# Two layers of cross-attention and expert feed-forward over short token sequences

A Trainium2 kernel in raw Bass, and a series of changes to it. Each change is traced through the code, then its result is given.

The kernel gives each engine its own instruction block and orders the blocks only by semaphores. The sync engine streams the context and expert weights into SBUF slots, and the tensor engine transposes and multiplies into eight PSUM banks, which the scalar and vector engines empty. In the attention stage a loop runs over eight pairs: `turn` transposes context pieces into banks 3 to 6, `score` fills banks 0 to 2, and the exponentials are transposed into banks 3 to 5, copied to `probsT` and multiplied with the context slots. Some semaphores are seeded by `pe.sem_inc` before a loop, so that the first trip finds its buffers free. In the expert stage `h_done`, `silu_done` and `hT_ready` pass `bank[2 * h]` and `silu[h]` between the tensor, scalar and vector engines.

## The inputs

The reference program's inputs, by name, type and shape:

~~~text
x: float32 [16, 56, 512]
ctx_4096: float32 [16, 1500, 512]
L0_xattn_conv_w: float32 [1, 2, 7]
L0_xattn_bn_gamma: float32 [1]
L0_xattn_bn_beta: float32 [1]
L0_ffn_router_w: float32 [512, 16]
L0_ffn_router_b: float32 [16]
L0_ffn_router_bias: float32 [16]
L0_ffn_ew1: float32 [16, 512, 128]
L0_ffn_eb1: float32 [16, 128]
L0_ffn_ew2: float32 [16, 512, 128]
L0_ffn_eb2: float32 [16, 128]
L0_ffn_ew3: float32 [16, 128, 512]
L0_ffn_eb3: float32 [16, 512]
L0_ffn_sw1: float32 [512, 256]
L0_ffn_sb1: float32 [256]
L0_ffn_sw2: float32 [512, 256]
L0_ffn_sb2: float32 [256]
L0_ffn_sw3: float32 [256, 512]
L0_ffn_sb3: float32 [512]
L1_xattn_Wq: float32 [512, 512]
L1_xattn_bq: float32 [512]
L1_xattn_Wk: float32 [512, 512]
L1_xattn_bk: float32 [512]
L1_ffn_W_base: float32 [512, 512]
L1_ffn_b_base: float32 [512]
L1_ffn_W_gate: float32 [8, 512]
L1_ffn_W_thr: float32 [512]
L1_ffn_b_thr: float32 [1]
L1_ffn_A_w: float32 [8, 16, 512]
L1_ffn_B_w: float32 [8, 512, 16]
~~~

## The kernel

This version passes the check below. Parts that the changes do not touch are left out, as marked.

~~~python
from contextlib import ExitStack
import concourse.bass as bass
from concourse import mybir
F32 = mybir.dt.float32
I32 = mybir.dt.int32
ALU = mybir.AluOpType
ACT = mybir.ActivationFunctionType
AX = mybir.AxisListType
P = 128
BIG = 3.0e38
EPS = 1e-5
class Chain:
    def __init__(self, eng, sem, base=0):
        self.eng, self.sem, self.base, self.n = eng, sem, base, 0
    def step(self, ins):
        self.n += 1
        return ins.then_inc(self.sem, 1)
    def settle(self):
        self.eng.wait_ge(self.sem, self.base + self.n)
    def link(self, ins):
        self.step(ins)
        self.settle()
def bass_xattn_ffn_layers(nc, A, out):
    x_dram, ctx_dram = A["x"], A["ctx_4096"]
    B, C, D = x_dram.shape
    S = ctx_dram.shape[1]
    KD = D // P
    SP = 125
    SJ = S // SP
    SG = SJ // 4
    GW = 4 * SP
    R = 64
    T = B // 2
    TOK = B * R
    TOPK = 34
    NS = 40
    E, INTER = A["L0_ffn_ew1"].shape[0], A["L0_ffn_ew1"].shape[2]
    ES = E + 2
    GR = 4
    E1, RK = A["L1_ffn_A_w"].shape[0], A["L1_ffn_A_w"].shape[1]
    SCALE = float(D) ** -0.5
    ctx = ExitStack()
    with ctx:
        def sb(name, shape, dt=F32):
            return ctx.enter_context(nc.sbuf_tensor(name, shape, dt))
        def sem(name):
            return ctx.enter_context(nc.semaphore(name))
        PS = [ctx.enter_context(nc.psum_tensor(f"bank{i}", [P, 512], F32)) for i in range(3, 8)]
        PS3 = ctx.enter_context(nc.psum_tensor("banks012", [P, 3, 512], F32))
# ... lines 50 to 55 left out
        big = sb("big", [P, 4 * SJ * D])
        slot = [big[:, s * SJ * D:(s + 1) * SJ * D].rearrange("p (j d) -> p j d", j=SJ) for s in range(4)]
        ctxT = [big[:, 2 * SJ * D + s * KD * S:2 * SJ * D + (s + 1) * KD * S].rearrange("p (k s) -> p k s", k=KD)
                for s in range(2)]
# ... lines 60 to 71 left out
        FT = [work[:, 2000 * s:2000 * s + 2000].rearrange("p (k n) -> p k n", k=KD) for s in range(2)]
# ... lines 73 to 113 left out
        sm = sb("sm", [P, 8])
        lg = sb("lg", [P, T, E])
        lg2 = sb("lg2", [P, T, E])
        tv = sb("tv", [P, T, 4])
        gm = sb("gm", [P, T, GR])
        gq, gq2 = (pair2[:, n:n + T * GR * GR].rearrange("p (t e) -> p t e", t=T) for n in (0, 512))
        gate = sb("gate", [P, T, ES])
        am = sb("am", [P, 8])
        names = """wait_over act_over zeroed bias_loaded x_loaded const_loaded w_loaded ctx_loaded slot_free tp_done tp_evac ctxT_free
            ln_var ln_root ln_ready lnT_done lnT_evac pre_done pre_evac ph1 conv_in bn_a bn_b bn_c sig_in sig_out
            attT delta_ready delta_done delta_added router_done gates_ready gateT_done gateT_evac
            y0_done y_added wexp_loaded wexp_used h_done silu_done hT_ready y_done dve_ln dve_p1 dve_conv
            dve_rt dve_moe dve_at dve_fin pool_bias cslot_loaded cslot_free q_done q_evac q_ring qbk_done qbk_ready
            ft_done ft_act ft_dve s_done neg_bias exp_done pt_done pt_evac o_done o_added gl_done exp9 w_ready
            h9_done hw_ready hwT_done hwT_evac fin_done fin_added stored pre_dve pre_cc logits_exp ft_free1""".split()
        s = {n: sem(n) for n in names}
        ctx_loaded = [sem(f"ctx_loaded{n}") for n in range(2)]
        cslot_loaded = [sem(f"cslot_loaded{n}") for n in range(4)]
        wexp_loaded = [sem(f"wexp_loaded{n}") for n in range(2)]
        def pairs_hw(t):
            return pair2[:, t * P:(t + 1) * P]
        block = ctx.enter_context(nc.Block())
        @block.sync
        def _(sp):
            sp.wait_ge(s["zeroed"], 1)
            for j in range(2):
                sp.dma_start(xnat[R * j:R * j + C, :, :],
                             x_dram.rearrange("(t j) c d -> j c t d", j=2)[j]).then_inc(s["x_loaded"], 16)
            sp.dma_start(ident[:, :], A["ident"]).then_inc(s["const_loaded"], 16)
            sp.dma_start(pathmean[:, :], A["pathmean"]).then_inc(s["const_loaded"], 16)
            sp.dma_start(lower[:, :], A["lower"]).then_inc(s["const_loaded"], 16)
            sp.dma_start(reset[:, :], A["reset"]).then_inc(s["const_loaded"], 16)
            with sp.Fori(0, T) as i:
                for p in range(2):
                    sp.wait_ge(s["slot_free"], 2 * i + p + 1)
                    sp.dma_start(slot[p][0:SP], ctx_dram[2 * i + p].rearrange("(j p) d -> p j d", p=SP)).then_inc(ctx_loaded[p], 16)
            def expert_load(n, sl, e=None, h=None):
                sp.wait_ge(s["wexp_used"], n + 1)
                if h is None:
                    w1, w2, w3d = A["L0_ffn_ew1"][e], A["L0_ffn_ew2"][e], A["L0_ffn_ew3"][e]
                else:
                    c = slice(h * INTER, (h + 1) * INTER)
                    w1, w2, w3d = A["L0_ffn_sw1"][:, c], A["L0_ffn_sw2"][:, c], A["L0_ffn_sw3"][c, :]
                sp.dma_start(w12[sl][:, 0], w1.rearrange("(k p) n -> p k n", p=P)).then_inc(wexp_loaded[sl], 16)
                sp.dma_start(w12[sl][:, 1], w2.rearrange("(k p) n -> p k n", p=P)).then_inc(wexp_loaded[sl], 16)
                sp.dma_start(w3[sl], w3d).then_inc(wexp_loaded[sl], 16)
            sp.wait_ge(s["pre_evac"], PRE_ACT)
            for m, v in enumerate((A["L0_ffn_sb3"], A["L1_ffn_b_base"])):
                sp.dma_start(bias_bc[:, m, :], v.rearrange("(a n) -> a n", a=1).broadcast_to([P, D])).then_inc(s["bias_loaded"], 16)
            for h in range(2):
                expert_load(h, h, h=h)
            with sp.Fori(0, E // 2) as i:
                for p in range(2):
                    expert_load(2 * i + p + 2, p, e=2 * i + p)
            sp.wait_ge(s["ph1"], B)
            with sp.Fori(0, B // 4) as i:
                for p in range(4):
                    sp.wait_ge(s["cslot_free"], 4 * i + p + 1)
                    sp.dma_start(slot[p][0:SP], ctx_dram[4 * i + p].rearrange("(j p) d -> p j d", p=SP)).then_inc(cslot_loaded[p], 16)
            for t in range(T):
                sp.wait_ge(s["fin_added"], t + 1)
                for j in range(2):
                    sp.dma_start(out[2 * t + j], xnat[R * j:R * j + C, t, :]).then_inc(s["stored"], 16)
            sp.wait_ge(s["stored"], 32 * T)
        @block.gpsimd
        def _(pool):
            pool.memset(xnat[:, :, :], 0.0).then_inc(s["zeroed"], 1)
            pool.memset(ones[:, :], 1.0).then_inc(s["zeroed"], 1)
            pool.memset(gate[:, :, E:ES], 1.0).then_inc(s["zeroed"], 1)
            pool.memset(cpad[:, :, :], 0.0).then_inc(s["zeroed"], 1)
            pool.wait_ge(s["lnT_evac"], T)
            pool.memset(crucial, 0.0).then_inc(s["zeroed"], 1)
            pool.wait_ge(s["bias_loaded"], 32)
            for stage, which in ((2, 0), (4, 1)):
                pool.wait_ge(s["ln_ready"], stage * T)
                for t in range(T):
                    pool.tensor_tensor(xnat[:, t, :], xnat[:, t, :], bias_bc[:, which, :], ALU.add).then_inc(s["pool_bias"], 1)
                if which == 0:
                    pool.wait_ge(s["q_evac"], 2 * KD)
                    pool.wait_ge(s["qbk_done"], 1)
                    with pool.Fori(0, T // 2) as i:
                        for p in range(2):
                            pool.wait_ge(s["o_done"], 2 * i + p + 1)
                            pool.tensor_copy(qring[:, p], qT[:, :, bass.ds((2 * i + p) * P, P)]).then_inc(s["q_ring"], 1)
        @block.scalar
        def _(act):
            def load(dst, src):
                act.dma_start(dst, src).then_inc(s["w_loaded"], 16)
            def row(a):
                return a.rearrange("(a n) -> a n", a=1)
            load(wq, A["L1_xattn_Wq"].rearrange("(k p) n -> p k n", p=P))
            load(wk, A["L1_xattn_Wk"].rearrange("(k p) n -> p k n", p=P))
            load(wb, A["L1_ffn_W_base"].rearrange("(k p) n -> p k n", p=P))
            load(aw, A["L1_ffn_A_w"].rearrange("e r d -> (e r) d"))
            for c in range(KD):
                load(bw[:, c, :].rearrange("p (e r) -> p e r", e=E1),
                     A["L1_ffn_B_w"][:, c * P:(c + 1) * P, :].rearrange("e p r -> p e r"))
            load(rw[:, :, :], A["L0_ffn_router_w"].rearrange("(k p) n -> p k n", p=P))
            load(rows12[0:4, :], A["L1_ffn_W_thr"].rearrange("(k p) -> k p", p=P))
            load(rows12[4:8, :], A["L1_xattn_bk"].rearrange("(k p) -> k p", p=P))
            load(rows12[8:12, :], A["L1_xattn_bq"].rearrange("(k p) -> k p", p=P))
            load(gaterows, A["L1_ffn_W_gate"])
            for m in range(2):
                load(b12rows[0:E, m, :], A[f"L0_ffn_eb{m + 1}"])
                load(b12rows[E:ES, m, :], A[f"L0_ffn_sb{m + 1}"].rearrange("(h p) -> h p", p=P))
            load(eb3[:, :], A["L0_ffn_eb3"])
            load(rb_bc[:, 0, :], row(A["L0_ffn_router_b"]).broadcast_to([P, E]))
            load(rb_bc[:, 1, :], row(A["L0_ffn_router_bias"]).broadcast_to([P, E]))
            load(cw_bc[:, 0:14], A["L0_xattn_conv_w"].rearrange("a c k -> a (c k)").broadcast_to([P, 14]))
            load(cw_bc[:, 14:15], row(A["L0_xattn_bn_gamma"]).broadcast_to([P, 1]))
            load(cw_bc[:, 15:16], row(A["L0_xattn_bn_beta"]).broadcast_to([P, 1]))
            load(bthr_bc[:, :], row(A["L1_ffn_b_thr"]).broadcast_to([P, 1]))
            act.sem_inc(s["tp_evac"], 4)
            def ln_root(stage):
                act.wait_ge(s["ln_var"], stage + 1)
                act.activation(lns[:, :], lnv[:, :], ACT.Sqrt).then_inc(s["ln_root"], 1)
            def ln_evac(stage):
                for t in range(T):
                    act.wait_ge(s["lnT_done"], stage * T + t + 1)
                    act.activation(xnT[:, :, t * P:(t + 1) * P],
                                   bank[4 + t % 4].rearrange("p (k n) -> p k n", k=KD), ACT.Copy).then_inc(s["lnT_evac"], 1)
            ln_root(0)
            ln_evac(0)
            n = [0]
            def pre(dst, src):
                act.activation(dst, src, ACT.Copy).then_inc(s["pre_evac"], 1)
            def pre_wait():
                n[0] += 1
                act.wait_ge(s["pre_done"], n[0])
                return bank[4 + (n[0] - 1) % 4]
            b = pre_wait()
            pre(cols12[:, :], b[:, 0:12])
            pre(b12[:, 0, :], b[:, 16:16 + ES])
            pre(b12[:, 1, :], b[:, 48:48 + ES])
            pre(agT[:, :, P:P + E1], b[:, 80:80 + KD * E1].rearrange("p (k n) -> p k n", k=KD))
            pre(agT[:, :, P + E1], b[:, 0:4])
            b = pre_wait()
            pre(agT[:, :, 0:P], b.rearrange("p (k n) -> p k n", k=KD))
            b = pre_wait()
            pre(bT[:, :], b)
            for k in range(KD):
                b = pre_wait()
                pre(wbT[:, k, :], b)
            for k in range(KD):
                b = pre_wait()
                pre(mq[:, k, :], b)
            b = pre_wait()
            pre(uv[:, :, :], b[:, 0:8].rearrange("p (m k) -> p m k", m=2))
            pre(bqk[:, 5:6], b[:, 8:9])
            with act.Fori(0, T) as i:
                for p in range(2):
                    act.wait_ge(s["ctxT_free"], 2 * i + p + 1)
                    for g in range(KD * SG):
                        act.wait_ge(s["tp_done"], (2 * i + p) * KD * SG + g + 1)
                        act.activation(ctxT[p][:, g // SG, (g % SG) * GW:(g % SG + 1) * GW],
                                       bank[g % 4][:, 0:GW], ACT.Copy).then_inc(s["tp_evac"], 1)
            act.wait_ge(s["bn_c"], 1)
            act.activation(sm[:, 4:5], sm[:, 3:4], ACT.Sqrt).then_inc(s["sig_out"], 1)
            act.wait_ge(s["sig_in"], 1)
            act.activation(zc[:, :], zc[:, :], ACT.Sigmoid).then_inc(s["sig_out"], 1)
            ln_root(1)
            ln_evac(1)
            act.wait_ge(s["gates_ready"], 1)
            act.activation(lg2[:, :, :], lg[:, :, :], ACT.Exp).then_inc(s["logits_exp"], 1)
            def expert(n, e):
                for h in range(2):
                    act.wait_ge(s["h_done"], 2 * n + h + 1)
                    act.sem_inc(s["act_over"], 1)
                    act.activation(silu[h], bank[2 * h], ACT.Silu,
                                   bias=b12[:, 0, e]).then_inc(s["silu_done"], 1)
            for h in range(2):
                expert(h, slice(E + h, E + h + 1))
            with act.Fori(0, E // 2) as i:
                for p in range(2):
                    expert(2 * i + p + 2, bass.ds(2 * i + p, 1))
            ln_root(2)
            ln_evac(2)
            for y in range(2 * KD):
                act.wait_ge(s["q_done"], y + 1)
                act.activation(qT[:, y // 2, (y % 2) * 512:(y % 2 + 1) * 512], bank[4 + y % 4], ACT.Identity,
                               bias=uv[:, 1, y // 2:y // 2 + 1]).then_inc(s["q_evac"], 1)
            with act.Fori(0, T // 2) as i:
                for p in range(2):
                    pair = 2 * i + p
                    for g in range(0, 24, 2):
                        act.wait_ge(s["ft_done"], pair * 24 + g + 1)
                        if g >= 8 or g < 8:
                            act.wait_ge(s["s_done"], pair * 6 + g // 4 + 1)
                        act.activation(FT[g // 4 % 2][:, g % 4, :], bank[3 + g % 4][:, 0:GW], ACT.Copy).then_inc(s["ft_act"], 1)
                    act.wait_ge(s["neg_bias"], pair + 1)
                    act.activation(probs.rearrange("p (g n) -> p g n", g=SG), PS3[:, :, 0:GW], ACT.Exp,
                                   bias=am[:, 2:3], scale=SCALE, accum_out=am[:, 3:4]).then_inc(s["exp_done"], 1)
                    for g in range(SG):
                        act.wait_ge(s["pt_done"], pair * SG + g + 1)
                        act.activation(probsT[0:SP, 4 * g:4 * g + 4, :], bank[3 + g][0:SP, :].rearrange("p (j n) -> p j n", j=4),
                                       ACT.Copy).then_inc(s["pt_evac"], 1)
            ln_root(3)
            ln_evac(3)
            act.wait_ge(s["w_ready"], 1)
            act.activation(lg2[:, :, 0:9], lg[:, :, 0:9], ACT.Exp).then_inc(s["exp9"], 1)
            for t in range(2):
                act.wait_ge(s["hwT_done"], t + 1)
                act.activation(hT[:, t * 512:(t + 1) * 512], bank[2 + t], ACT.Copy).then_inc(s["hwT_evac"], 1)
        @block.tensor
        def _(pe):
            pe.sem_inc(s["slot_free"], 2)
            pe.sem_inc(s["wexp_used"], 2)
            pe.sem_inc(s["cslot_free"], 4)
            pe.sem_inc(s["o_done"], 2)
            pe.sem_inc(s["s_done"], 2)
            def mm(o, l, r, first, last):
                return pe.matmul(o, l, r, start=first, stop=last)
            def ln_turn(stage):
                for t in range(T):
                    pe.wait_ge(s["ln_ready"], stage * T + t + 1)
                    if t >= 4:
                        pe.wait_ge(s["lnT_evac"], stage * T + t - 3)
                    for k in range(KD):
                        ins = pe.transpose(bank[4 + t % 4][:, k * P:(k + 1) * P], normed[:, t, k * P:(k + 1) * P], ident[:, :])
                    ins.then_inc(s["lnT_done"], 1)
            pe.wait_ge(s["const_loaded"], 64)
            ln_turn(0)
            n = [0]
            freed = [0, 0, 0, 0]
            def job(evacs, build):
                if n[0] >= 4:
                    pe.wait_ge(s["pre_evac"], freed[n[0] % 4])
                else:
                    pe.wait_ge(s["lnT_evac"], T)
                build(bank[4 + n[0] % 4]).then_inc(s["pre_done"], 1)
                n[0] += 1
                job.total += evacs
                freed[(n[0] - 1) % 4] = job.total
            job.total = 0
            def j_rows(b):
                pe.transpose(b[:, 0:12], rows12, ident[0:12, 0:12])
                for m in range(2):
                    pe.transpose(b[:, 16 + 32 * m:16 + 32 * m + ES], b12rows[:, m, :], ident[0:ES, 0:ES])
                for k in range(KD):
                    ins = pe.transpose(b[:, 80 + k * E1:80 + (k + 1) * E1], gaterows[:, k * P:(k + 1) * P], ident[0:E1, 0:E1])
                return ins
            def j_aw(b):
                for k in range(KD):
                    ins = pe.transpose(b[:, k * P:(k + 1) * P], aw[:, k * P:(k + 1) * P], ident[:, :])
                return ins
            def j_bw(b):
                for c in range(KD):
                    ins = pe.transpose(b[:, c * P:(c + 1) * P], bw[:, c, :], ident[:, :])
                return ins
            def j_wb(k):
                def build(b):
                    for c in range(KD):
                        ins = pe.transpose(b[:, c * P:(c + 1) * P], wb[:, c, k * P:(k + 1) * P], ident[:, :])
                    return ins
                return build
            def j_mq(x):
                def build(b):
                    for k in range(KD):
                        ins = mm(b, wq[:, k, x * P:(x + 1) * P], wk[:, k, :], k == 0, k == KD - 1)
                    return ins
                return build
            def j_uv(b):
                for m, (w, at) in enumerate(((wq, 4), (wk, 8))):
                    for x in range(KD):
                        for k in range(KD):
                            mm(b[:, 4 * m + x:4 * m + x + 1], w[:, k, x * P:(x + 1) * P], cols12[:, at + k:at + k + 1],
                               k == 0, k == KD - 1)
                pe.wait_ge(s["pre_cc"], 1)
                return mm(b[:, 8:9], ones[:, :], bqk[:, 4:5], True, True)
# ... lines 383 to 392 left out
            with pe.Fori(0, T) as i:
                for p in range(2):
                    pe.wait_ge(ctx_loaded[p], (i + 1) * 16)
                    for g in range(KD * SG):
                        pe.wait_ge(s["tp_evac"], (2 * i + p) * KD * SG + g + 1)
                        k = g // SG
                        for q in range(4):
                            ins = pe.transpose(bank[g % 4][:, q * SP:(q + 1) * SP],
                                               slot[p][0:SP, 4 * (g % SG) + q, k * P:(k + 1) * P], ident[0:SP, 0:SP])
                        ins.then_inc(s["tp_done"], 1)
                    pe.wait_ge(s["tp_done"], (2 * i + p + 1) * KD * SG)
                    pe.sem_inc(s["slot_free"], 1)
            pe.wait_ge(s["pre_evac"], PRE_ACT)
            pe.wait_ge(s["conv_in"], 1)
# ... lines 407 to 428 left out
            def expert(n, sl, turn):
                pe.wait_ge(wexp_loaded[sl], turn * 48)
                for h in range(2):
                    if not (isinstance(n, int) and n == 0):
                        pe.wait_ge(s["hT_ready"], 2 * n - 2 + h + 1)
                    for m in range(2):
                        for k in range(KD):
                            ins = mm(bank[2 * h + m], w12[sl][:, m, k, :], xnT[:, k, h * 512:(h + 1) * 512], k == 0, k == KD - 1)
                    ins.then_inc(s["h_done"], 1)
                for t in range(T):
                    if t % 4 == 0:
                        pe.wait_ge(s["hT_ready"], 2 * n + t // 4 + 1)
                    if not (isinstance(n, int) and n == 0 and t < 4):
                        pe.wait_ge(s["y_added"], n * T + t - 3)
                    ins = mm(bank[4 + t % 4], hT[:, t * P:(t + 1) * P], w3[sl], True, True)
                    ins.then_inc(s["y_done"], 1)
                pe.wait_ge(s["y_done"], (n + 1) * T)
                pe.sem_inc(s["wexp_used"], 1)
            pe.wait_ge(s["logits_exp"], 1)
            for h in range(2):
                expert(h, h, 1)
            with pe.Fori(0, E // 2) as i:
                for p in range(2):
                    expert(2 * i + p + 2, p, i + 2)
            for t in range(T):
                pe.wait_ge(s["gates_ready"], 2)
                pe.wait_ge(s["hT_ready"], 2 * ES)
                ins = pe.transpose(bank[t // 4][0:E, (t % 4) * P:(t % 4 + 1) * P], gate[:, t, 0:E], ident[:, :])
            ins.then_inc(s["gateT_done"], 1)
            pe.wait_ge(s["gateT_evac"], 2)
            for t in range(T):
                pe.wait_ge(s["y_added"], ES * T + t - 3)
                mm(bank[4 + t % 4], gateT[:, t * P:(t + 1) * P], eb3[:, :], True, True).then_inc(s["y_done"], 1)
            ln_turn(2)
            pe.wait_ge(s["lnT_evac"], 3 * T)
            for y in range(2 * KD):
                if y >= 4:
                    pe.wait_ge(s["q_evac"], y - 3)
                for k in range(KD):
                    ins = mm(bank[4 + y % 4], mq[:, k, (y // 2) * P:(y // 2 + 1) * P],
                             xnT[:, k, (y % 2) * 512:(y % 2 + 1) * 512], k == 0, k == KD - 1)
                ins.then_inc(s["q_done"], 1)
            for t in range(T):
                for k in range(KD):
                    ins = mm(bank[0][:, t:t + 1], xnT[:, k, t * P:(t + 1) * P], uv[:, 0, k:k + 1], k == 0, k == KD - 1)
            ins.then_inc(s["qbk_done"], 1)
            pe.wait_ge(s["qbk_ready"], 1)
            pe.wait_ge(s["q_evac"], 2 * KD)
            def turn(pair, sl, u):
                g, a = u // 2, u % 2
                for k in range(KD):
                    nn = 4 * u + k
                    w, own = ("ft_act", "ft_dve")[nn % 2], nn // 2
                    pe.wait_ge(s[w], pair * 12 + own + 1)
                    for q in range(4):
                        ins = pe.transpose(bank[3 + nn % 4][:, q * SP:(q + 1) * SP],
                                           slot[sl + a][0:SP, 4 * g + q, k * P:(k + 1) * P], ident[0:SP, 0:SP])
                    ins.then_inc(s["ft_done"], 1)
            def score(pair, p, u):
                g, a = u // 2, u % 2
                pe.wait_ge(s["ft_act"], pair * 12 + 2 * (u + 1) + 2)
                pe.wait_ge(s["ft_dve"], pair * 12 + 2 * (u + 1) + 2)
                for k in range(KD):
                    ins = mm(bank[g][R * a:R * a + R, 0:GW], qring[:, p, k, R * a:R * a + R], FT[u % 2][:, k, :], k == 0, k == KD - 1)
                ins.then_inc(s["s_done"], 1)
            pe.sem_inc(s["ft_act"], 2)
            pe.sem_inc(s["ft_dve"], 2)
            pe.sem_inc(s["exp_done"], 1)
            pe.sem_inc(s["o_added"], 1)
            with pe.Fori(0, T // 2) as i:
                for p in range(2):
                    pair = 2 * i + p
                    for a in range(2):
                        pe.wait_ge(cslot_loaded[2 * p + a], (i + 1) * 16)
                    pe.wait_ge(s["q_ring"], pair + 1)
                    pe.wait_ge(s["pt_evac"], pair * SG)
                    turn(pair, 2 * p, 0)
                    for u in range(6):
                        if u < 5:
                            turn(pair, 2 * p, u + 1)
                        if u == 0:
                            pe.wait_ge(s["exp_done"], pair + 1)
                        score(pair, p, u)
                    pe.wait_ge(s["exp_done"], pair + 2)
                    pe.wait_ge(s["ft_act"], (pair + 1) * 12 + 2)
                    pe.wait_ge(s["ft_dve"], (pair + 1) * 12 + 2)
                    for g in range(SG):
                        for q in range(4):
                            ins = pe.transpose(bank[3 + g][0:SP, q * P:(q + 1) * P], probs[:, (4 * g + q) * SP:(4 * g + q + 1) * SP], ident[:, :])
                        ins.then_inc(s["pt_done"], 1)
                    pe.wait_ge(s["o_added"], pair + 1)
                    pe.wait_ge(s["pt_evac"], (pair + 1) * SG)
                    for j in range(SJ):
                        for a in range(2):
                            ins = mm(bank[7][R * a:R * a + R, :], probsT[0:SP, j, R * a:R * a + R], slot[2 * p + a][0:SP, j, :],
                                     j == 0, j == SJ - 1)
                    ins.then_inc(s["o_done"], 1)
                    pe.wait_ge(s["o_done"], pair + 3)
                    pe.sem_inc(s["cslot_free"], 2)
            ln_turn(3)
            pe.wait_ge(s["lnT_evac"], 4 * T)
            for t in range(T):
                for k in range(KD):
                    ins = mm(bank[0][:, t * 9:(t + 1) * 9], xnT[:, k, t * P:(t + 1) * P], agT[:, k, P:P + 9], k == 0, k == KD - 1)
            ins.then_inc(s["gl_done"], 1)
            for t in range(T):
                for k in range(KD):
                    ins = mm(bank[2 + t // 4][:, (t % 4) * P:(t % 4 + 1) * P], xnT[:, k, t * P:(t + 1) * P], agT[:, k, 0:P], k == 0, k == KD - 1)
                if t % 4 == 3:
                    ins.then_inc(s["h9_done"], 1)
            for t in range(T):
                if t % 4 == 0:
                    pe.wait_ge(s["hw_ready"], t // 4 + 1)
                ins = pe.transpose(bank[2 + t // 4][:, (t % 4) * P:(t % 4 + 1) * P], pairs_hw(t), ident[:, :])
                if t % 4 == 3:
                    ins.then_inc(s["hwT_done"], 1)
            for t in range(T):
                if t >= 4:
                    pe.wait_ge(s["fin_added"], t - 3)
                for k in range(KD):
                    mm(bank[4 + t % 4], xnT[:, k, t * P:(t + 1) * P], wbT[:, k, :], k == 0, False)
                pe.wait_ge(s["hwT_evac"], t // 4 + 1)
                mm(bank[4 + t % 4], hT[:, t * P:(t + 1) * P], bT[:, :], False, True).then_inc(s["fin_done"], 1)
        @block.vector
        def _(dve):
            ln = Chain(dve, s["dve_ln"])
            def layernorm(stage):
                for t in range(T):
                    ln.step(dve.bn_stats(bnst[:, t, :], xnat[:, t, :]))
                ln.settle()
                for t in range(T):
                    ln.step(dve.bn_aggr(bnmv[:, t, :], bnst[:, t, :]))
                ln.settle()
                dve.tensor_scalar(lnv[:, :], bnmv[:, :, 1], EPS, None, ALU.add).then_inc(s["ln_var"], 1)
                dve.wait_ge(s["ln_root"], stage + 1)
                ln.link(dve.reciprocal(lnr[:, :], lns[:, :]))
                for t in range(T):
                    dve.tensor_scalar(normed[:, t, :], xnat[:, t, :], bnmv[:, t, 0:1], lnr[:, t:t + 1],
                                      ALU.subtract, ALU.mult).then_inc(s["ln_ready"], 1)
            dve.sem_inc(s["ctxT_free"], 2)
            dve.wait_ge(s["zeroed"], 2)
            dve.wait_ge(s["x_loaded"], 32)
            layernorm(0)
            pc = Chain(dve, s["pre_dve"])
            dve.wait_ge(s["pre_evac"], 1)
            pc.link(dve.tensor_tensor(bqk[:, 0:KD], cols12[:, 4:8], cols12[:, 8:12], ALU.mult))
            dve.tensor_reduce(bqk[:, 4:5], bqk[:, 0:KD], AX.X, ALU.add).then_inc(s["pre_cc"], 1)
            dve.wait_ge(s["lnT_evac"], T)
            dve.wait_ge(s["zeroed"], 5)
            dve.wait_ge(s["const_loaded"], 64)
            STEPS = 19 + 18
            def bc(ap, n):
                return ap.unsqueeze(2).broadcast_to([P, KD, n])
            with dve.Fori(0, T) as i:
                for p in range(2):
                    b = 2 * i + p
                    ch = Chain(dve, s["dve_p1"], b * PH1_STEPS)
                    dve.wait_ge(s["tp_evac"], (b + 1) * KD * SG + 4)
                    ch.step(dve.tensor_copy(cand[:, :, :], ctxT[p][:, :, 0:C]))
                    for r in range(NS // 8):
                        dve.sem_inc(s["wait_over"], 1)
                        for k in range(KD):
                            ch.step(dve.max(top[:, k, 8 * r:8 * r + 8], ctxT[p][:, k, :]))
                        ch.settle()
                        if r < NS // 8 - 1:
                            dve.sem_inc(s["wait_over"], 1)
                            for k in range(KD):
                                ch.step(dve.match_replace(out=ctxT[p][:, k, :], in_to_replace=top[:, k, 8 * r:8 * r + 8],
                                                          in_values=ctxT[p][:, k, :], imm_value=-BIG))
                            ch.settle()
                    dve.sem_inc(s["ctxT_free"], 1)
                    thr = top[:, :, TOPK - 1]
                    ch.link(dve.tensor_tensor(f2[:, :, 0:TOPK], top[:, :, 0:TOPK], bc(thr, TOPK), ALU.is_gt))
# ... lines 602 to 618 left out
                    assert ch.n == PH1_STEPS, ch.n
                    dve.sem_inc(s["ph1"], 1)
            cv = Chain(dve, s["dve_conv"])
            cv.step(dve.tensor_scalar(st[:, 1, :, 0, :], st[:, 1, :, 0, :], 1.0 / C, float(C / TOPK), ALU.mult, ALU.mult))
            cv.link(dve.tensor_scalar(st[:, 1, :, 1, :], st[:, 1, :, 1, :], 1.0 / C, float(C / (C - TOPK)), ALU.mult, ALU.mult))
            dve.sem_inc(s["conv_in"], 1)
            dve.wait_ge(s["bn_a"], 1)
            turned = bank[4][:, 0:2 * P].rearrange("p (c n) -> p c n", c=2)
# ... lines 627 to 643 left out
            cv.link(dve.bn_aggr(sm[:, 0:2], bnst[:, 0, :]))
            dve.sem_inc(s["bn_b"], 1)
            dve.wait_ge(s["bn_a"], 2)
            cv.link(dve.tensor_tensor(sm[:, 2:3], sm[:, 0:1], bank[5][:, 0:1], ALU.subtract))
            cv.step(dve.tensor_copy(sm[:, 6:7], bank[5][:, 0:1]))
            cv.link(dve.tensor_tensor(sm[:, 2:3], sm[:, 2:3], sm[:, 2:3], ALU.mult))
            cv.link(dve.tensor_tensor(sm[:, 2:3], sm[:, 2:3], sm[:, 1:2], ALU.add))
            dve.sem_inc(s["bn_b"], 1)
            dve.wait_ge(s["bn_a"], 3)
            cv.link(dve.tensor_scalar(sm[:, 3:4], bank[5][:, 1:2], EPS, None, ALU.add))
            dve.sem_inc(s["bn_c"], 1)
            dve.wait_ge(s["sig_out"], 1)
            cv.link(dve.reciprocal(sm[:, 5:6], sm[:, 4:5]))
            cv.link(dve.tensor_scalar(zc[:, :], zc[:, :], sm[:, 6:7], sm[:, 5:6], ALU.subtract, ALU.mult))
            cv.link(dve.tensor_scalar(zc[:, :], zc[:, :], cw_bc[:, 14:15], cw_bc[:, 15:16], ALU.mult, ALU.add))
            cv.link(dve.tensor_scalar(zc[:, :], zc[:, :], 0.0, None, ALU.max))
            dve.sem_inc(s["sig_in"], 1)
            dve.wait_ge(s["attT"], 1)
            cv.link(dve.tensor_copy(attA[:, :], bank[6][:, 0:P]))
            def gates_of(k, path):
                return attA[:, (2 * k + path) * B:(2 * k + path + 1) * B].unsqueeze(2).broadcast_to([P, B, R])
# ... lines 665 to 674 left out
            cv.settle()
            dve.sem_inc(s["delta_ready"], 1)
            for t in range(T):
                dve.wait_ge(s["delta_done"], t + 1)
# ... lines 679 to 684 left out
            def over(ap, n):
                return ap.unsqueeze(2).broadcast_to([P, ap.shape[1], n])
            def per_tile(ap):
                return ap.unsqueeze(1).broadcast_to([P, T, ap.shape[1]])
            rt.link(dve.tensor_tensor(lg[:, :, :], logits, per_tile(rb_bc[:, 0, :]), ALU.add))
            rt.link(dve.tensor_reduce(tv[:, :, 0], lg[:, :, :], AX.X, ALU.max))
            rt.link(dve.tensor_tensor(lg[:, :, :], lg[:, :, :], over(tv[:, :, 0], E), ALU.subtract))
            dve.sem_inc(s["gates_ready"], 1)
            dve.wait_ge(s["logits_exp"], 1)
            rt.link(dve.tensor_reduce(tv[:, :, 1], lg2[:, :, :], AX.X, ALU.add))
# ... lines 695 to 698 left out
            def ranks(v, n, low, q, q2, res):
                for t in range(T):
                    mine = v[:, t, :].unsqueeze(2).broadcast_to([P, n, n])
                    other = v[:, t, :].unsqueeze(1).broadcast_to([P, n, n])
                    rt.step(dve.tensor_tensor(q(t), other, mine, ALU.is_gt))
                    rt.link(dve.tensor_tensor(q2(t), other, mine, ALU.is_equal))
                    rt.link(dve.tensor_tensor(q2(t), q2(t), low, ALU.mult))
                    rt.link(dve.tensor_tensor(q(t), q(t), q2(t), ALU.add))
                    rt.link(dve.tensor_reduce(res[:, t, :], q(t), AX.X, ALU.add))
            dve.wait_ge(s["pre_evac"], PRE_ACT)
            def sq(tile, n):
                return lambda t: tile[:, t, :].rearrange("p (a b) -> p a b", a=n)
# ... lines 711 to 720 left out
            rt.link(dve.tensor_tensor(gate[:, :, 0:E], gate[:, :, 0:E], lg[:, :, :], ALU.mult))
            dve.sem_inc(s["gates_ready"], 1)
            def expert(n, e):
                for h in range(2):
                    dve.wait_ge(s["silu_done"], 2 * n + h + 1)
                    dve.scalar_tensor_tensor(out=hT[:, h * 512:(h + 1) * 512], in0=bank[2 * h + 1], scalar=b12[:, 1, e],
                                             in1=silu[h], op0=ALU.add, op1=ALU.mult).then_inc(s["hT_ready"], 1)
                for t in range(T):
                    dve.wait_ge(s["y_done"], n * T + t + 1)
                    if t == 0:
                        dve.wait_ge(s["y_added"], n * T)
                    dve.scalar_tensor_tensor(out=xnat[:, t, :], in0=bank[4 + t % 4], scalar=gate[:, t, e],
                                             in1=xnat[:, t, :], op0=ALU.mult, op1=ALU.add).then_inc(s["y_added"], 1)
# ... lines 734 to 776 left out
            fc.link(dve.tensor_scalar(lg[:, :, 8:9], g9[:, :, 8:9], bthr_bc[:, 0:1], -1.0, ALU.add, ALU.mult))
            dve.sem_inc(s["w_ready"], 1)
            dve.wait_ge(s["exp9"], 1)
            fc.step(dve.tensor_reduce(tv[:, :, 1], lg2[:, :, 0:E1], AX.X, ALU.add))
# ... lines 781 to 792 left out
            for h in range(2):
# ... lines 794 to 798 left out
                fc.settle()
                dve.sem_inc(s["hw_ready"], 1)
            dve.wait_ge(s["pool_bias"], 2 * T)
            for t in range(T):
                dve.wait_ge(s["fin_done"], t + 1)
                dve.tensor_tensor(xnat[:, t, :], xnat[:, t, :], bank[4 + t % 4], ALU.add).then_inc(s["fin_added"], 1)
PRE_ACT = 5 + 1 + 1 + 4 + 4 + 2
PH1_STEPS = 1 + 20 + 16 + 9 + 3 + 4
W_LOADS = 4 + 4 + 1 + 3 + 1 + 4 + 1 + 2 + 3 + 1
_INS = ['x', 'ctx_4096', 'L0_xattn_conv_w', 'L0_xattn_bn_gamma', 'L0_xattn_bn_beta', 'L0_ffn_router_w', 'L0_ffn_router_b',
# ... lines 809 to 812 left out
def _constants():
    import numpy as np
    p = np.arange(128)
    path = (p // 16) % 2
    low = [np.tril(np.ones((n, n), np.float32), -1).reshape(-1) for n in (4, 16)]
    reset = np.ones((4, 56), np.float32)
    reset[:, 0] = 0.0
    return {"ident": np.eye(128, dtype=np.float32),
            "pathmean": (path[:, None] == path[None, :]).astype(np.float32) / 64,
            "lower": np.tile(np.concatenate(low), (128, 1)),
            "reset": np.tile(reset.reshape(-1), (128, 1))}
def kernel(**inputs):
# ... lines 825 to 832 left out
    for name, v in given.items():
        a = _np.ascontiguousarray(v)
        arrays[f"in_{name}_dram"] = a
        A[name] = nc.dram_tensor(f"in_{name}_dram", a.shape, _mybir.dt.from_np(a.dtype), kind="ExternalInput").ap()
    out = nc.dram_tensor("out_0_dram", (16, 56, 512), _mybir.dt.float32, kind="ExternalOutput").ap()
# ... lines 838 to 841 left out
~~~

## The check

Each version is built for the chip and then run in the instruction-level simulator with its race detector on. The run must end, and the outputs must be finite and agree with the reference within bounds. A version can fail by a data race (a PSUM bank conflict among them), a semaphore race, a deadlock, NaN or inf, wrong values, a read of memory that it has not written, or a refusal by the build. The simulator fills memory that was never written with NaN and refuses most reads of bytes that still belong to an earlier tile.

## Change 1, to the kernel above

~~~diff
--- before.py
+++ after.py
@@ -278,7 +278,6 @@
             def expert(n, e):
                 for h in range(2):
                     act.wait_ge(s["h_done"], 2 * n + h + 1)
-                    act.sem_inc(s["act_over"], 1)
                     act.activation(silu[h], bank[2 * h], ACT.Silu,
                                    bias=b12[:, 0, e]).then_inc(s["silu_done"], 1)
             for h in range(2):
@@ -495,13 +494,14 @@
             pe.sem_inc(s["ft_dve"], 2)
             pe.sem_inc(s["exp_done"], 1)
             pe.sem_inc(s["o_added"], 1)
+            pe.sem_inc(s["pt_evac"], 1)
             with pe.Fori(0, T // 2) as i:
                 for p in range(2):
                     pair = 2 * i + p
                     for a in range(2):
                         pe.wait_ge(cslot_loaded[2 * p + a], (i + 1) * 16)
                     pe.wait_ge(s["q_ring"], pair + 1)
-                    pe.wait_ge(s["pt_evac"], pair * SG)
+                    pe.wait_ge(s["pt_evac"], pair * SG + 1)
                     turn(pair, 2 * p, 0)
                     for u in range(6):
                         if u < 5:
@@ -517,7 +517,7 @@
                             ins = pe.transpose(bank[3 + g][0:SP, q * P:(q + 1) * P], probs[:, (4 * g + q) * SP:(4 * g + q + 1) * SP], ident[:, :])
                         ins.then_inc(s["pt_done"], 1)
                     pe.wait_ge(s["o_added"], pair + 1)
-                    pe.wait_ge(s["pt_evac"], (pair + 1) * SG)
+                    pe.wait_ge(s["pt_evac"], (pair + 1) * SG + 1)
                     for j in range(SJ):
                         for a in range(2):
                             ins = mm(bank[7][R * a:R * a + R, :], probsT[0:SP, j, R * a:R * a + R], slot[2 * p + a][0:SP, j, :],
~~~

The change drops the `act_over` increment before the Silu activation, seeds `pt_evac` with one on the tensor engine and raises both `pt_evac` waits by one. Two things are to be checked: whether every wait on `pt_evac` counts the seed, so that each still stands for the same evacuations, and whether `h_done` alone orders the write of `silu[h]` after its last read.

`pe.sem_inc(s["pt_evac"], 1)` stands before the pair loop, and the scalar engine adds one for each `g in range(SG)`, with `SG` 3. The count is 4 once pair 0 is evacuated and 7 after pair 1. The wait before `turn` asks for 1 in pair 0, which the seed meets, and 4 in pair 1. The wait before the products asks for 4 and then 7. Each target is the seed plus the full evacuations, and these wait for `pt_done`, raised ahead of the later wait.

The last reader of `silu[h]` for expert n - 1 is the vector engine's `scalar_tensor_tensor`, which brings `hT_ready` to 2(n - 1) + h + 1. The tensor engine waits for `2 * n - 2 + h + 1`, the same number, before the products whose last one raises `h_done`. The Trainium skill ("PSUM — Partial Sum Buffer") says that an increment attached to an engine instruction fires on completion, so `h_done` follows that read. The dropped `sem_inc` made the scalar engine wait for nothing, no printed line waits on `act_over`, and the order stands without it.

Verdict: it passes the check.

Result: the version passed the check.

## Change 2, on top of change 1

~~~diff
--- before.py
+++ after.py
@@ -169,7 +169,7 @@
             with sp.Fori(0, B // 4) as i:
                 for p in range(4):
                     sp.wait_ge(s["cslot_free"], 4 * i + p + 1)
-                    sp.dma_start(slot[p][0:SP], ctx_dram[4 * i + p].rearrange("(j p) d -> p j d", p=SP)).then_inc(cslot_loaded[p], 16)
+                    sp.dma_start(slot[p][0:SP], ctx_dram[4 * i + p].rearrange("(j p) d -> p j d", p=SP)).then_inc(s["cslot_loaded"], 16)
             for t in range(T):
                 sp.wait_ge(s["fin_added"], t + 1)
                 for j in range(2):
@@ -278,6 +278,7 @@
             def expert(n, e):
                 for h in range(2):
                     act.wait_ge(s["h_done"], 2 * n + h + 1)
+                    act.sem_inc(s["act_over"], 1)
                     act.activation(silu[h], bank[2 * h], ACT.Silu,
                                    bias=b12[:, 0, e]).then_inc(s["silu_done"], 1)
             for h in range(2):
~~~

The change makes the second context load increment `s["cslot_loaded"]` instead of `cslot_loaded[p]`, and restores the `act_over` increment before the Silu activation. Two things are to be checked: whether the semaphores `cslot_loaded[2 * p + a]` that the tensor engine waits on receive the increments these waits need, and whether the `act_over` increment leaves the ordering of `silu[h]` and `bank[2 * h]` intact.

The sync engine's second context loop now ends in `.then_inc(s["cslot_loaded"], 16)`. That semaphore is made from `names`; the list `cslot_loaded = [sem(f"cslot_loaded{n}") for n in range(4)]` holds four others. `cslot_free` is seeded with 4, so the first trip issues four loads, and all 64 counts go to `s["cslot_loaded"]`. `cslot_loaded[0]`, which these loads had raised by 16 a trip, stays at 0. In pair 0 the tensor engine asks it for 16 and stops before `turn`.

The others then stop behind it. The sync engine needs `cslot_free` at 5, which comes from `pe.sem_inc(s["cslot_free"], 2)` at the end of pair 0. The scalar engine needs `ft_done` at 1, from `turn`. GpSimd passes `o_done` 1 and 2 on its seed and needs 3, from pair 0's products. None of these can move again.

The `act_over` increment waits for nothing. `bank[2 * h]` and `silu[h]` keep their chain: `h_done` before the activation, `silu_done` before the vector engine, `hT_ready` before the next expert's products. The slot wait alone is the deadlock.

Verdict: it deadlocks.

Result: the version deadlocked.

~~~text
DeadlockException: Deadlock detected!
simulate(): machine quiescent with 5 timeline(s) still parked — deadlock:
  The program has branches, so an instruction said to be still to come may never run.
  Core 0: PE is stuck at I-1646 (EventSemaphore): cslot_loaded0 (Sem183) is 0 and must be >= 16. Nothing found on this core adds to it.
  Core 0: SP is stuck at I-3655 (FusedRegOps, just before kernel.py:172): cslot_free (Sem151) is 4 and must be >= 5. PE I-1896 (EventSemaphore, just after kernel.py:325) would add 2, but comes 183 instructions after I-1646, where PE is stuck; 1 more instruction would add to it.
[cut]
~~~

## Change 3, on top of change 1

This one passes the check and is taken as given; later changes start from it.

~~~diff
--- before.py
+++ after.py
@@ -278,6 +278,7 @@
             def expert(n, e):
                 for h in range(2):
                     act.wait_ge(s["h_done"], 2 * n + h + 1)
+                    act.sem_inc(s["act_over"], 1)
                     act.activation(silu[h], bank[2 * h], ACT.Silu,
                                    bias=b12[:, 0, e]).then_inc(s["silu_done"], 1)
             for h in range(2):
~~~

## Change 4, on top of change 3

~~~diff
--- before.py
+++ after.py
@@ -502,7 +502,7 @@
                     for a in range(2):
                         pe.wait_ge(cslot_loaded[2 * p + a], (i + 1) * 16)
                     pe.wait_ge(s["q_ring"], pair + 1)
-                    pe.wait_ge(s["pt_evac"], pair * SG + 1)
+                    pe.wait_ge(s["pt_evac"], pair * SG)
                     turn(pair, 2 * p, 0)
                     for u in range(6):
                         if u < 5:
~~~

The change lowers the `pt_evac` wait before the first `turn` of each pair by one, leaving the seed and the later wait as they are. Two things are to be checked: whether all `SG` evacuations of the previous pair have finished reading the banks before `turn` overwrites them, and whether the later wait at `(pair + 1) * SG + 1` covers every evacuation into `probsT`.

With the seed of 1 and `SG` at 3, the lowered wait asks for 0 in pair 0 and 3 in pair 1. By itself 3 would be met by the seed and two evacuations, leaving the read of `bank[5]` uncovered. Ahead of it in the tensor engine's stream, however, stands pair 0's wait before the products, at `(0 + 1) * 3 + 1`, which is 4: the seed and all three evacuations. Every pair passes that wait before the next pair begins. When `turn` writes `bank[3 + nn % 4]`, the copies out of banks 3, 4 and 5 have therefore completed, since each `pt_evac` increment is attached to its activation.

The later wait asks for 4 in pair 0, 7 in pair 1 and 25 in pair 7. The scalar engine has added three per pair on top of the seed, so each number is reached only by the third copy of that pair. The three copies write `probsT[0:SP, 4 * g:4 * g + 4, :]` for g of 0, 1 and 2, which is all of `probsT` that the products read. The needed `pt_done` counts are raised before this wait, so it can also be met.

Verdict: it passes the check.

Result: the version passed the check.
